# New prologue and epilogue order for the two-phase software pipeline, with chunk work split into products and values and the first weight splits moved into the first norm

A Trainium2 kernel in raw Bass, reviewed for correctness before it was run.

## The reference

~~~python
import numpy as np
import jax
import jax.numpy as jnp
def _softmax(x, axis=-1):
    return jax.nn.softmax(x, axis=axis)
def _gelu(x):
    return jax.nn.gelu(x, approximate=True)
def _silu(x):
    return jax.nn.silu(x)
def _sigmoid(x):
    return jax.nn.sigmoid(x)
def _layernorm(x, axis=-1, eps=1e-05):
    m = jnp.mean(x, axis=axis, keepdims=True)
    v = jnp.var(x, axis=axis, keepdims=True)
    return (x - m) / jnp.sqrt(v + eps)
def _scatter_add(tgt, idx, src, axis=0):
    return tgt.at[idx].add(src)
def _segment_sum(src, seg, n):
    return jax.ops.segment_sum(src, seg, n)
kernel_name = 'mk_macaron_d1_jaxref_r4_c984bd'
def setup_inputs(seed: int=0):
    np.random.seed(seed)
    _w = jnp.asarray
    def _L0_attn_setup():
        import jax, jax.numpy as jnp
        import numpy as np
        B, T, C, H = (8, 512, 256, 16)
        S = C // H
        LN_EPS = 1e-05
        key = jax.random.key(seed)
        ks = jax.random.split(key, 12)
        w = lambda k: jax.random.normal(k, (C, C), dtype=jnp.float32) * 0.02
        return {'x': jax.random.normal(ks[0], (B, T, C), dtype=jnp.float32), 'time_mix_k': jax.random.uniform(ks[1], (1, 1, C), dtype=jnp.float32), 'time_mix_v': jax.random.uniform(ks[2], (1, 1, C), dtype=jnp.float32), 'time_mix_r': jax.random.uniform(ks[3], (1, 1, C), dtype=jnp.float32), 'time_decay': -jax.random.uniform(ks[4], (H, S), minval=0.1, maxval=5.0, dtype=jnp.float32), 'time_first': jax.random.uniform(ks[5], (H, S), dtype=jnp.float32), 'Wk': w(ks[6]), 'Wv': w(ks[7]), 'Wr': w(ks[8]), 'Wo': w(ks[9]), 'ln_g': jnp.ones((C,), jnp.float32), 'ln_b': jnp.zeros((C,), jnp.float32)}
    _L0_attn_in = _L0_attn_setup()
    def _L0_ffn_setup():
        import jax, jax.numpy as jnp
        import numpy as np
        H = 256
        I = 128
        E = 8
        TOP_K = 2
        N_SHARED = 2
        SHARED_I = I * N_SHARED
        SCALE = 2.5
        NORM_TOPK = True
        B, S = (2, 256)
        def _swiglu(x, wg, wu, wd):
            g = x @ wg.T
            u = x @ wu.T
            return jax.nn.silu(g) * u @ wd.T
        key = jax.random.key(seed)
        ks = jax.random.split(key, 8)
        std = 0.02
        return {'hidden_states': jax.random.normal(ks[0], (B, S, H), jnp.float32), 'gate_weight': jax.random.normal(ks[1], (E, H), jnp.float32) * std, 'w_gate': jax.random.normal(ks[2], (E, I, H), jnp.float32) * std, 'w_up': jax.random.normal(ks[3], (E, I, H), jnp.float32) * std, 'w_down': jax.random.normal(ks[4], (E, H, I), jnp.float32) * std, 'ws_gate': jax.random.normal(ks[5], (SHARED_I, H), jnp.float32) * std, 'ws_up': jax.random.normal(ks[6], (SHARED_I, H), jnp.float32) * std, 'ws_down': jax.random.normal(ks[7], (H, SHARED_I), jnp.float32) * std}
    _L0_ffn_in = _L0_ffn_setup()
    _d = {'L0_attn_x': _L0_attn_in['x'], 'L0_attn_time_mix_k': _L0_attn_in['time_mix_k'], 'L0_attn_time_mix_v': _L0_attn_in['time_mix_v'], 'L0_attn_time_mix_r': _L0_attn_in['time_mix_r'], 'L0_attn_time_decay': _L0_attn_in['time_decay'], 'L0_attn_time_first': _L0_attn_in['time_first'], 'L0_attn_Wk': _L0_attn_in['Wk'], 'L0_attn_Wv': _L0_attn_in['Wv'], 'L0_attn_Wr': _L0_attn_in['Wr'], 'L0_attn_Wo': _L0_attn_in['Wo'], 'L0_attn_ln_g': _L0_attn_in['ln_g'], 'L0_attn_ln_b': _L0_attn_in['ln_b'], 'L0_ffn_gate_weight': _L0_ffn_in['gate_weight'], 'L0_ffn_w_gate': _L0_ffn_in['w_gate'], 'L0_ffn_w_up': _L0_ffn_in['w_up'], 'L0_ffn_w_down': _L0_ffn_in['w_down'], 'L0_ffn_ws_gate': _L0_ffn_in['ws_gate'], 'L0_ffn_ws_up': _L0_ffn_in['ws_up'], 'L0_ffn_ws_down': _L0_ffn_in['ws_down']}
    _x0 = _d['L0_attn_x']
    _d['L0_attn_x'] = jax.random.normal(jax.random.fold_in(jax.random.key(seed), 1), (16, 512, 256), dtype=_x0.dtype)
    del _x0
    return _d
def reference(L0_attn_x, L0_attn_time_mix_k, L0_attn_time_mix_v, L0_attn_time_mix_r, L0_attn_time_decay, L0_attn_time_first, L0_attn_Wk, L0_attn_Wv, L0_attn_Wr, L0_attn_Wo, L0_attn_ln_g, L0_attn_ln_b, L0_ffn_gate_weight, L0_ffn_w_gate, L0_ffn_w_up, L0_ffn_w_down, L0_ffn_ws_gate, L0_ffn_ws_up, L0_ffn_ws_down):
    def _L0_attn_ref(x, time_mix_k, time_mix_v, time_mix_r, time_decay, time_first, Wk, Wv, Wr, Wo, ln_g, ln_b):
        import jax, jax.numpy as jnp
        import numpy as np
        B, T, C, H = (8, 512, 256, 16)
        S = C // H
        LN_EPS = 1e-05
        Bx, Tx, Cx = x.shape
        xx = jnp.pad(x, ((0, 0), (1, 0), (0, 0)))[:, :-1]
        xk = x * time_mix_k + xx * (1 - time_mix_k)
        xv = x * time_mix_v + xx * (1 - time_mix_v)
        xr = x * time_mix_r + xx * (1 - time_mix_r)
        proj = lambda z, W: jnp.einsum('btc,dc->btd', z, W).reshape(Bx, Tx, H, S)
        k = proj(xk, Wk)
        v = proj(xv, Wv)
        r = proj(xr, Wr)
        kv = k * v
        decay = jnp.exp(time_decay)
        def step(state, inp):
            kv_t, r_t = inp
            state = kv_t + decay * state
            o = r_t * (time_first * kv_t + state)
            return (state, o)
        kvT = jnp.swapaxes(kv, 0, 1)
        rT = jnp.swapaxes(r, 0, 1)
        _, outT = jax.lax.scan(step, jnp.zeros((Bx, H, S), x.dtype), (kvT, rT))
        out = jnp.swapaxes(outT, 0, 1).reshape(Bx, Tx, Cx)
        mu = out.mean(-1, keepdims=True)
        var = out.var(-1, keepdims=True)
        out = (out - mu) / jnp.sqrt(var + LN_EPS) * ln_g + ln_b
        return jnp.einsum('btc,dc->btd', out, Wo)
    def _L0_ffn_ref(hidden_states, gate_weight, w_gate, w_up, w_down, ws_gate, ws_up, ws_down):
        import jax, jax.numpy as jnp
        import numpy as np
        H = 256
        I = 128
        E = 8
        TOP_K = 2
        N_SHARED = 2
        SHARED_I = I * N_SHARED
        SCALE = 2.5
        NORM_TOPK = True
        B, S = (2, 256)
        def _swiglu(x, wg, wu, wd):
            g = x @ wg.T
            u = x @ wu.T
            return jax.nn.silu(g) * u @ wd.T
        b, s, h = hidden_states.shape
        x = hidden_states.reshape(-1, h)
        shared_out = _swiglu(x, ws_gate, ws_up, ws_down)
        logits = x.astype(jnp.float32) @ gate_weight.astype(jnp.float32).T
        scores = jax.nn.sigmoid(logits)
        topk_w, topk_idx = jax.lax.top_k(scores, TOP_K)
        if TOP_K > 1 and NORM_TOPK:
            topk_w = topk_w / (topk_w.sum(-1, keepdims=True) + 1e-20)
        topk_w = topk_w * SCALE
        onehot = jax.nn.one_hot(topk_idx, E, dtype=topk_w.dtype)
        combine = jnp.einsum('tk,tke->te', topk_w, onehot)
        g = jnp.einsum('th,eih->tei', x, w_gate)
        u = jnp.einsum('th,eih->tei', x, w_up)
        hmid = jax.nn.silu(g) * u
        y = jnp.einsum('tei,ehi->teh', hmid, w_down)
        routed_out = jnp.einsum('te,teh->th', combine, y)
        out = (routed_out + shared_out).reshape(b, s, h)
        return out
    x = L0_attn_x
    x = x + 0.5 * _L0_ffn_ref(_layernorm(x, axis=-1), L0_ffn_gate_weight, L0_ffn_w_gate, L0_ffn_w_up, L0_ffn_w_down, L0_ffn_ws_gate, L0_ffn_ws_up, L0_ffn_ws_down)
    x = x + _L0_attn_ref(_layernorm(x, axis=-1), L0_attn_time_mix_k, L0_attn_time_mix_v, L0_attn_time_mix_r, L0_attn_time_decay, L0_attn_time_first, L0_attn_Wk, L0_attn_Wv, L0_attn_Wr, L0_attn_Wo, L0_attn_ln_g, L0_attn_ln_b)
    x = x + 0.5 * _L0_ffn_ref(_layernorm(x, axis=-1), L0_ffn_gate_weight, L0_ffn_w_gate, L0_ffn_w_up, L0_ffn_w_down, L0_ffn_ws_gate, L0_ffn_ws_up, L0_ffn_ws_down)
    return x
_drawn_inputs = setup_inputs
def setup_inputs(seed=0):
    import zlib
    import numpy as np
    out = dict(_drawn_inputs(seed))
    spreads = {'L0_attn_ln_g': (1.0, 0.2), 'L0_attn_ln_b': (0.0, 0.1)}
    factors = {'L0_ffn_gate_weight': 3.372,
     'L0_ffn_w_gate': 2.924,
     'L0_ffn_w_up': 2.887,
     'L0_ffn_w_down': 2.89,
     'L0_ffn_ws_gate': 3.501,
     'L0_ffn_ws_up': 3.46,
     'L0_ffn_ws_down': 3.463}
    for name, (base, spread) in spreads.items():
        noise = np.random.default_rng([zlib.crc32(name.encode()), seed]).standard_normal(out[name].shape)
        drawn = base * np.exp(spread * noise) if base else spread * noise
        out[name] = jnp.asarray(drawn.astype(out[name].dtype))
    for name, factor in factors.items():
        out[name] = (out[name] * factor).astype(out[name].dtype)
    return out
~~~

## The kernel before

This version passed the check below.

Parts that the change does not touch are left out, as marked.

~~~python
from contextlib import ExitStack
import concourse.bass as bass
from concourse import mybir
F32 = mybir.dt.float32
F16 = mybir.dt.float16
U32 = mybir.dt.uint32
ALU = mybir.AluOpType
ACT = mybir.ActivationFunctionType
P = 128
EPS = 1e-5
TOPK = 2
ROUTE_SCALE = 2.5
W_SCALE = 256.0
W_UNSCALE = 1.0 / W_SCALE
STEPS = 20
HALF = STEPS // 2
def upto(s, per=1, part=0):
    i, off = s
    return i * per + (off * per + part + 1)
def residuals(phase, s, n_seq):
    i, off = s
    if phase == "A":
        return 2 if isinstance(i, int) and i + off == 0 else i * 4 + off * 4
    return min(4 * (i + off) + 6, 4 * n_seq) if isinstance(i, int) else i * 4 + (off * 4 + 6)
def step_tables(n_chunks, n_shared):
    pe_mid = {0: [("r_proj", -1)], 2: [("scan_turn", -1)], 4: [("turn", -1, "o2")],
# ... lines 27 to 40 left out
    dve_pre = {0: [("scan", -1, 1)], 1: [("receptance", -1)],
# ... lines 42 to 44 left out
               12: [("stats", 0, "2")], 13: [("norm", 0, "2")], 14: [("shift_diff", 0)],
               15: [("mix", 0, 0), ("mix", 0, 1)], 16: [("mix", 0, 2), ("mix", 0, 3)],
               17: [("mix_lo", 0, 2), ("mix_lo", 0, 3)],
               18: [("kv", 0, 0), ("mix", 0, 4), ("mix", 0, 5)],
               19: [("kv", 0, 1), ("mix_lo", 0, 4), ("mix_lo", 0, 5)]}
    dve_post = {0: [("bonus", -1, 0), ("bonus", -1, 1)], 1: [("residual", -2, "B")],
                3: [("norm", -1, "o")], 4: [("stats", 1, "1")], 5: [("out_residual", -1)],
                6: [("norm", -1, "3")], 7: [("norm", 1, "1")],
                8: [("top2", -1, "B")], 9: [("combine", -1, "B")], 11: [("residual", 0, "A")], 12: [("top2", 1, "A")],
                14: [("combine", 1, "A")],
                16: [("mix_lo", 0, 0), ("mix_lo", 0, 1)],
                19: [("scan", 0, 0)]}
    tables = {e: [] for e in ("pe", "act", "dve", "pool", "sp")}
    for k in range(STEPS):
        f, c = ("A", k) if k < HALF else ("B", k - HALF)
        seq = 0 if f == "A" else -1
        back = {n: (("A", k - n, 0) if k - n < HALF else ("B", k - n - HALF, -1)) if k >= n
                else ("B", HALF + k - n, -2) for n in (1, 2)}
        pe = [("gate_up", seq, f, c)]
        pe += pe_mid.get(k, []) + [("down", back[2][2], back[2][0], back[2][1])] + pe_post.get(k, [])
        tables["pe"].append(pe)
        last = (back[1][2], back[1][0], back[1][1])
        tables["act"].append([("hidden_hi", *last)] + act_pre.get(k, []) + [("silu", seq, f, c)]
                             + act_post.get(k, []))
        weigh = [("weigh", seq, f, c)] if c >= n_shared else []
        tables["dve"].append([("hidden_lo", *last)] + dve_pre.get(k, []) + [("gated", seq, f, c)]
                             + weigh + dve_post.get(k, []))
        tables["pool"].append({3: [("rstd", -1, "o")], 4: [("rstd", 1, "1")], 6: [("rstd", -1, "3")],
                               8: [("route_exp", -1, "B")], 12: [("rstd", 0, "2"),
                               ("route_exp", 1, "A")]}.get(k, []))
        tables["sp"].append({1: [("load_norm", 1), ("store", -2)],
                             10: [("spread", -1, "B")], 11: [("load", 1)],
                              16: [("spread", 1, "A")]}.get(k, []))
    return tables
def program(nc, x, w_chunks, w_attn, w_router, channels, comb_dram, out):
    NSEQ, T, C = x.shape
    NCH = w_chunks.shape[0]
    KC = C // P
    NT = T // P
    NE = w_router.shape[2]
    NSH = NCH - NE
    GU = 2 * KC * P
    assert NCH == HALF and T == 512 and C == 256
    MIX_K, MIX_V, MIX_R, DECAY, FIRST, LN_G, LN_B = range(7)
    WAHEAD = 3
    HBUF = 5
    assert NCH % HBUF == 0 and NCH % 2 == 0
    PHASE = {"1": "A", "3": "B"}
    tables = step_tables(NCH, NSH)
    KINDS = {"gate_up": "chunk", "silu": "chunk", "gated": "chunk",
             "weigh": "chunk", "hidden_hi": "hidden", "hidden_lo": "hidden", "down": "down",
             "residual": "residual"}
    START, STOP, LAST = 1, NSEQ - 2, NSEQ - 1
    def kind(what, off):
        return KINDS.get(what, "prep" if off == 1 else "chain")
    ALL = ("chunk", "hidden", "down", "residual", "prep", "chain")
    FFN = ("chunk", "hidden", "down")
    REST = ("residual", "prep", "chain")
    prologue = [(-1, k, ALL) for k in range(STEPS)] + [(0, k, ALL) for k in range(HALF)]
    prologue += [(0, k, ("prep",)) for k in (10, 11, 12)]
    prologue += [(0, 10, ("hidden",)), (1, 0, ("chunk",)), (0, 10, ("down", "chain"))]
    prologue += [(0, k, ("prep",)) for k in (13, 14)]
    prologue += [(1, 1, FFN), (0, 11, ("down", "residual", "chain"))]
    prologue += [(0, k, ("prep",)) for k in range(15, STEPS)]
    chain = [(0, k, ("residual", "chain")) for k in range(12, STEPS)]
    chain += [(1, k, REST) for k in range(HALF)]
    for c in range(2, HALF):
        prologue.append((1, c, FFN))
        prologue += chain[len(chain) * (c - 2) // (HALF - 2):len(chain) * (c - 1) // (HALF - 2)]
    epilogue = [(STOP, k, ALL) for k in range(HALF, STEPS)] + [(LAST, k, ALL) for k in range(HALF)]
    chain = [(LAST, k, REST) for k in range(HALF, STEPS)]
    chain += [(LAST + 1, k, REST if k != 1 else ("prep", "chain")) for k in range(7)]
    for c in range(HALF):
        epilogue.append((LAST, HALF + c, FFN))
        epilogue += chain[len(chain) * c // HALF:len(chain) * (c + 1) // HALF]
    epilogue += [(LAST + 1, k, REST) for k in range(7, HALF)]
    epilogue += [(LAST + 1, 0, ("hidden",)), (LAST + 1, 10, ALL), (LAST + 1, 0, ("down",)),
                 (LAST + 1, 11, ALL), (LAST + 1, 1, ("down", "residual"))]
    epilogue += [(LAST + 1, k, ALL) for k in range(12, STEPS)]
    epilogue += [(LAST + 2, k, ALL) for k in range(2)]
    loop = [(0, k) for k in range(HALF, STEPS)] + [(1, k) for k in range(HALF)]
    def live(i, off):
        return not isinstance(i, int) or 0 <= i + off < NSEQ
    def walk(eng, table, do):
        def steps(some):
            for i, k, kinds in some:
                for what, off, *args in table[k]:
                    if live(i, off) and kind(what, off) in kinds:
                        do[what]((i, off), *args)
        steps(prologue)
        with eng.Fori(START, STOP) as i:
            for later, k in loop:
                for what, off, *args in table[k]:
                    do[what]((i, off + later), *args)
        steps(epilogue)
    def whole_stream(table):
        order = prologue + [(i + later, k, ALL) for i in range(START, STOP) for later, k in loop]
        for i, k, kinds in order + epilogue:
            for what, off, *args in table[k]:
                if live(i, off) and kind(what, off) in kinds:
                    yield what, i + off, args
    OUT_BANK, RING = 0, (2, 3, 4, 5, 6, 7)
    USES = {"gate_up": 2, "turn": 2, "scan_turn": 2, "out_proj": 2, "kv_proj": 2, "r_proj": 2,
            "router": 1, "router_turn": 1}
    PASSED = {"router_turn": 2}
    banks, before, held = {}, {}, {}
    n_ring = 0
    for what, seq, args in whole_stream(tables["pe"]):
        for b in range(USES.get(what, 0)):
            bank = RING[n_ring % len(RING)]
            n_ring += 1
            banks[what, *args, b, seq] = bank
            if bank in held:
                t, s = held[bank]
                before[what, *args, b, seq] = (t, s - seq)
            held[bank] = ((what, *args, b), seq)
        n_ring += PASSED.get(what, 0)
    IN_LOOP = NSEQ // 2
    assert all(banks[t] == banks[*t[:-1], IN_LOOP + 1] and before[t] == before[*t[:-1], IN_LOOP + 1]
               for t in banks if t[-1] == IN_LOOP)
    def at(s):
        i, off = s
        return i + off if isinstance(i, int) else IN_LOOP
    def bank_of(s, *task_b):
        return banks[*task_b, at(s)]
    with ExitStack() as ctx:
        def sb(name, shape, dt=F32):
            return ctx.enter_context(nc.sbuf_tensor(name, shape, dt))
        def sem(name):
            return ctx.enter_context(nc.semaphore(name))
        ps = ctx.enter_context(nc.psum_tensor("ps", [P, 8, 512], F32))
        w_hi = sb("w_hi", [P, NCH, GU + C], F16)
        w_lo = sb("w_lo", [P, NCH, GU + C], F16)
        a_hi = sb("a_hi", [P, 4, KC, C], F16)
        a_lo = sb("a_lo", [P, 4, KC, C], F16)
# ... lines 180 to 183 left out
        decay = sb("decay", [P, KC])
        arena = sb("arena", [P, NCH * (GU + C) + 4 * KC * C])
        w_stage = arena[:, 0:NCH * (GU + C)].rearrange("p (c n) -> p c n", c=NCH)
        a_stage = arena[:, NCH * (GU + C):].rearrange("p (a k n) -> p a k n", a=4, k=KC)
        mix32 = arena[:, 0:6 * T].rearrange("p (j t) -> p j t", j=6)
        def tile_at(n):
# ... lines 190 to 203 left out
        LNS = ("1", "2", "o", "3")
# ... lines 205 to 236 left out
        AT_ONCE = 2
        spread_t = {f: sb(f"spread_t{f}", [P, NE, T]) for f in "AB"}
        w_in = [sem(f"w_in{c}") for c in range(NCH)]
        attn_in, router_in, chan_in = sem("attn_in"), sem("router_in"), sem("chan_in")
        x_in, x_norm_in, stored = sem("x_in"), sem("x_norm_in"), sem("stored")
# ... lines 242 to 279 left out
        def x2_of(s):
            return x_norm if at(s) == LAST else x2
        def own_wait(eng, signal, value):
            eng.wait_ge(consts, 2)
            eng.wait_ge(signal, value)
        def silu_before(s, f, c):
            i, off = s
            if c >= 2:
                return s, f, c - 2
            prev, other = ((i, off - 2), "B") if f == "A" else ((i, off + 1), "A")
            if live(i, prev[1]):
                return prev, other, c + NCH - 2
            return ((i, off - 1), f, c + NCH - 2) if live(i, off - 1) else (None, f, c)
        def released(task, s):
            what, *args, b = task
            if what == "gate_up":
                f, c = args
                return (silu_done, gated_done)[b][f], upto(s, NCH, c)
            if what == "turn":
                n = args[0]
# ... lines 300 to 317 left out
        def _(sp):
            x_tok = x.rearrange("s (j p) c -> s p j c", p=P)
            out_tok = out.rearrange("s (j p) c -> s p j c", p=P)
            def load_next(s):
                i, off = s
                if isinstance(i, int) and i + off == 0:
                    return
                sp.wait_ge(residual_done, residuals("A", (i, off - 1), NSEQ))
# ... lines 326 to 330 left out
            def load_norm(s):
                i, off = s
                if isinstance(i, int) and i + off == 0:
                    return
                sp.wait_ge(norm_done["1"], i + off)
# ... lines 336 to 345 left out
            sp.dma_start(r_stage[:], w_router).then_inc(router_in, 16)
            for c in range(0, NCH):
                sp.dma_start(w_stage[:, c, :], w_chunks[c]).then_inc(w_in[c], 16)
            sp.dma_start(x0[:], x_tok[0]).then_inc(x_in, 16)
# ... lines 350 to 380 left out
        def _(pe):
            def bank_free(s, *task_b):
                if (*task_b, at(s)) in before:
                    task, rel = before[(*task_b, at(s))]
                    pe.wait_ge(*released(task, (s[0], s[1] + rel)))
                return bank_of(s, *task_b)
            def three(out_ap, hi_w, lo_w, hi_x, lo_x, first, last, lone):
                nc.tensor.matmul(out_ap, hi_w, hi_x, start=first, stop=False, skip_group_check=lone)
                nc.tensor.matmul(out_ap, lo_w, hi_x, start=False, stop=False, skip_group_check=lone)
                return nc.tensor.matmul(out_ap, hi_w, lo_x, start=False, stop=last,
                                        skip_group_check=lone)
            def gate_up(s, f, c):
                i, off = s
                if c == 0:
                    pe.wait_ge(turned_lo["1" if f == "A" else "3"], upto(s, KC, KC - 1))
                if f == "A" and isinstance(i, int) and i + off == 0:
                    pe.wait_ge(w_split, c + 2)
                for b, done in ((0, gate_done), (1, up_done)):
                    bank = bank_free(s, "gate_up", f, c, b)
                    for k in range(KC):
                        cols = slice(k * 2 * P + b * P, k * 2 * P + (b + 1) * P)
                        mm = three(ps[:, bank, :], w_hi[:, c, cols], w_lo[:, c, cols],
                                   xh[f][:, k, :], xl[f][:, k, :], k == 0, k == KC - 1, False)
                    mm.then_inc(done[f], 1)
            def down(s, f, c):
                i, off = s
                pe.wait_ge(lo_done[f], upto(s, NCH, c))
                if c == 0 and not (f == "A" and isinstance(i, int) and i + off == 0):
                    if f == "A":
                        pe.wait_ge(residual_done, i * 4 + (off * 4 - 2))
                    else:
                        v = i * 4 + (off * 4 + 4)
                        pe.wait_ge(residual_done, min(v, 4 * NSEQ - 2) if isinstance(i, int) else v)
                b = c % HBUF
                for j in range(NT):
                    tok = slice(j * P, (j + 1) * P)
                    half = ps[:, OUT_BANK + j // 2, (j % 2) * C:(j % 2 + 1) * C]
                    wh, wl = w_hi[:, c, GU:], w_lo[:, c, GU:]
                    nc.tensor.matmul(half, hid_h[:, b, tok], wh, start=(c == 0 and j % 2 == 0),
                                     stop=False, skip_group_check=True)
                    nc.tensor.matmul(half, hid_h[:, b, tok], wl, start=False, stop=False,
                                     skip_group_check=True)
                    mm = nc.tensor.matmul(half, hid_l[:, b, tok], wh, start=False,
                                          stop=(c == NCH - 1 and j % 2 == 1), skip_group_check=True)
                mm.then_inc(down_done[f], 1)
            def turn(s, n):
# ... lines 427 to 447 left out
            def first_attn(s):
                if isinstance(s[0], int) and sum(s) == 0:
                    pe.wait_ge(w_split, NCH + 2)
            def r_proj(s):
                pe.wait_ge(mix_lo_done, upto(s, 6, 5))
# ... lines 453 to 465 left out
            def out_proj(s):
                pe.wait_ge(o_lo_done, upto(s, KC, KC - 1))
                for b in range(2):
                    bank = bank_free(s, "out_proj", b)
                    for j in range(2):
                        tok = slice((2 * b + j) * P, (2 * b + j + 1) * P)
                        half = ps[:, bank, j * C:(j + 1) * C]
                        for k in range(KC):
                            nc.tensor.matmul(half, oh[:, k, tok], a_hi[:, 3, k, :],
                                             start=(k == 0 and j == 0), stop=False,
                                             skip_group_check=True)
                            nc.tensor.matmul(half, oh[:, k, tok], a_lo[:, 3, k, :], start=False,
                                             stop=False, skip_group_check=True)
                            mm = nc.tensor.matmul(half, ol[:, k, tok], a_hi[:, 3, k, :], start=False,
                                                  stop=(k == KC - 1 and j == 1),
                                                  skip_group_check=True)
                    mm.then_inc(out_proj_done, 1)
            def router(s, f):
                pe.wait_ge(turned_lo["1" if f == "A" else "3"], upto(s, KC, KC - 1))
                if f == "A" and isinstance(s[0], int) and sum(s) == 0:
                    pe.wait_ge(w_split, 1)
                bank = bank_free(s, "router", f, 0)
                for j in range(NT):
                    tok = slice(j * P, (j + 1) * P)
                    cell = ps[:, bank, j * NE:(j + 1) * NE]
                    for k in range(KC):
                        nc.tensor.matmul(cell, xh[f][:, k, tok], r_hi[:, k, :],
                                         start=(j == 0 and k == 0), stop=False, skip_group_check=True)
                        nc.tensor.matmul(cell, xh[f][:, k, tok], r_lo[:, k, :], start=False,
                                         stop=False, skip_group_check=True)
                        mm = nc.tensor.matmul(cell, xl[f][:, k, tok], r_hi[:, k, :], start=False,
                                              stop=(j == NT - 1 and k == KC - 1),
                                              skip_group_check=True)
                mm.then_inc(router_done[f], 1)
# ... lines 500 to 507 left out
            walk(pe, tables["pe"], {
                "gate_up": gate_up, "down": down, "turn": turn,
                "kv_proj": kv_proj, "r_proj": r_proj, "scan_turn": scan_turn, "out_proj": out_proj,
                "router": router, "router_turn": router_turn})
        @block.scalar
        def _(act):
            act.dma_start(chan[:], channels).then_inc(chan_in, 16)
            def split_weights(c):
                if c < 0:
                    act.wait_ge(router_in, 16)
                    nc.scalar.activation(r_hi[:], r_stage[:], ACT.Copy, scale=W_SCALE)\
                        .then_inc(w_hi_done, 1)
                elif c < NCH:
                    act.wait_ge(w_in[c], 16)
                    nc.scalar.activation(w_hi[:, c, :], w_stage[:, c, :], ACT.Copy, scale=W_SCALE)\
                        .then_inc(w_hi_done, 1)
                else:
                    act.wait_ge(attn_in, 16)
                    nc.scalar.activation(a_hi[:], a_stage, ACT.Copy, scale=W_SCALE)\
                        .then_inc(w_hi_done, 1)
            def silu(s, f, c):
                if f == "A" and isinstance(s[0], int) and sum(s) == 0:
                    if c + WAHEAD <= NCH:
                        split_weights(c + WAHEAD)
                act.wait_ge(gate_done[f], upto(s, NCH, c))
                last, lf, lc = silu_before(s, f, c)
                if last is not None:
                    act.wait_ge(gated_done[lf], upto(last, NCH, lc))
                nc.scalar.activation(silu_t[:, c % 2, :], ps[:, bank_of(s, "gate_up", f, c, 0), :],
                                     ACT.Silu, scale=W_UNSCALE).then_inc(silu_done[f], 1)
            def hidden_hi(s, f, c):
                if c < NSH:
                    act.wait_ge(gated_done[f], upto(s, NCH, c))
                else:
                    act.wait_ge(weigh_done[f], upto(s, NE, c - NSH))
                b = c % HBUF
# ... lines 544 to 581 left out
            nc.scalar.activation(silu_t[:, 1, 0:1], ident[:, 0:1], ACT.Silu)
            for c in range(-1, WAHEAD):
                split_weights(c)
            act.wait_ge(chan_in, 16)
            walk(act, tables["act"], {
                "silu": silu, "hidden_hi": hidden_hi, "x_hi": x_hi, "mix_in": mix_in,
                "mix_hi": mix_hi, "k_copy": k_copy, "r_copy": r_copy, "o_copy": o_copy,
                "o_affine": o_affine, "o_hi": o_hi, "router_turned": router_turned})
        @block.vector
        def _(dve):
            v = nc.vector
            def split_weights(c):
                dve.wait_ge(w_hi_done, c + 2)
                if c < 0:
                    hi, lo, full = r_hi[:], r_lo[:], r_stage[:]
                elif c < NCH:
                    hi, lo, full = w_hi[:, c, :], w_lo[:, c, :], w_stage[:, c, :]
                else:
                    flat = "p a k n -> p (a k n)"
                    hi, lo, full = (a_hi[:].rearrange(flat), a_lo[:].rearrange(flat),
                                    a_stage.rearrange(flat))
                v.scalar_tensor_tensor(out=lo, in0=full, scalar=W_SCALE, in1=hi, op0=ALU.mult,
                                       op1=ALU.subtract).then_inc(w_split, 1)
            def gated(s, f, c):
                if f == "A" and isinstance(s[0], int) and sum(s) == 0:
                    if c + WAHEAD <= NCH:
                        split_weights(c + WAHEAD)
                dve.wait_ge(silu_done[f], upto(s, NCH, c))
                dve.wait_ge(up_done[f], upto(s, NCH, c))
                to = hid if c < NSH else gated_t
                v.scalar_tensor_tensor(out=to[:, c % 2, :], in0=ps[:, bank_of(s, "gate_up", f, c, 1), :],
                                       scalar=W_UNSCALE, in1=silu_t[:, c % 2, :], op0=ALU.mult,
                                       op1=ALU.mult).then_inc(gated_done[f], 1)
            def weigh(s, f, c):
                dve.wait_ge(gated_done[f], upto(s, NCH, c))
                dve.wait_ge(spread_in[f][(c - NSH) // AT_ONCE], upto(s, 16, 15))
                v.tensor_tensor(hid[:, c % 2, :], gated_t[:, c % 2, :],
                                spread_t[f][:, c - NSH, :], ALU.mult)\
                    .then_inc(weigh_done[f], 1)
            def hidden_lo(s, f, c):
                dve.wait_ge(hi_done[f], upto(s, NCH, c))
                b = c % HBUF
                v.tensor_tensor(hid_l[:, b, :], hid[:, c % 2, :], hid_h[:, b, :], ALU.subtract)\
                    .then_inc(lo_done[f], 1)
            def residual(s, f):
                i, off = s
                dve.wait_ge(down_done[f], upto(s, NCH, NCH - 1))
                if f == "A":
                    dve.wait_ge(x_in, upto(s, 16, 15))
                else:
                    dve.wait_ge(x2_done, upto(s, 2, 1))
                    if not (isinstance(i, int) and i + off == 0):
                        dve.wait_ge(stored, i * 16 + off * 16)
                src, dst = (x0, x1) if f == "A" else (x2_of(s), x3)
                for b in range(2):
                    v.scalar_tensor_tensor(
                        out=dst[:, 2 * b:2 * b + 2, :].rearrange("p j c -> p (j c)"),
                        in0=ps[:, OUT_BANK + b, :], scalar=0.5 * W_UNSCALE,
                        in1=src[:, 2 * b:2 * b + 2, :].rearrange("p j c -> p (j c)"),
                        op0=ALU.mult, op1=ALU.add).then_inc(residual_done, 1)
            def stats(s, n):
                of_all = upto(s) if isinstance(s[0], int) else dve.to_reg(upto(s))
                if n == "1":
                    dve.wait_ge(x_norm_in, upto(s, 16, 15))
                elif n == "2":
                    dve.wait_ge(residual_done, residuals("A", s, NSEQ))
                elif n == "o":
                    dve.wait_ge(o_copied, upto(s, 2, 1))
                else:
                    dve.wait_ge(x2_done, upto(s, 2, 1))
                x_in_ln = x2_of(s) if n == "3" else ln_in[n]
                for j in range(NT):
                    ins = v.bn_stats(out=stat[n][:, j, :], in_=x_in_ln[:, j, :])
                ins.then_inc(stats_done[n], 1)
                own_wait(dve, stats_done[n], of_all)
                for j in range(NT):
                    ins = v.bn_aggr(out=mean_var[n][:, j, :], in_=stat[n][:, j, :])
                ins.then_inc(moments_done[n], 1)
            def norm(s, n):
                dve.wait_ge(moments_done[n], upto(s))
                dve.wait_ge(rstd_done[n], upto(s))
                x_in_ln = x2_of(s) if n == "3" else ln_in[n]
                for j in range(NT):
                    ins = v.tensor_scalar(normed[n][:, j, :], x_in_ln[:, j, :],
                                          mean_var[n][:, j, 0:1], rstd_t[n][:, j:j + 1],
                                          ALU.subtract, ALU.mult)
                ins.then_inc(norm_done[n], 1)
            def x_lo(s, n, m):
                dve.wait_ge(turned_hi[n], upto(s, KC, m))
                v.tensor_tensor(xl[PHASE[n]][:, m, :], ps[:, bank_of(s, "turn", n, m), :],
                                xh[PHASE[n]][:, m, :], ALU.subtract).then_inc(turned_lo[n], 1)
            def shift_diff(s):
                dve.wait_ge(mix_in_done, upto(s, KC, KC - 1))
                v.tensor_tensor(diff, shifted[:, :, 1:T + 1], shifted[:, :, 0:T], ALU.subtract)\
                    .then_inc(diff_done, 1)
            def mix(s, j):
                which, m = divmod(j, KC)
                dve.wait_ge(diff_done, upto(s))
                v.scalar_tensor_tensor(out=mix32[:, j, :], in0=diff[:, m, :],
                                       scalar=chan[:, MIX_K + which, m:m + 1],
                                       in1=shifted[:, m, 0:T], op0=ALU.mult, op1=ALU.add)\
                    .then_inc(mix_done, 1)
            def mix_lo(s, j):
                dve.wait_ge(mix_hi_done, upto(s, 6, j))
                v.tensor_tensor(mix_l[:, j, :], mix32[:, j, :], mix_h[:, j, :], ALU.subtract)\
                    .then_inc(mix_lo_done, 1)
            def kv(s, m):
                dve.wait_ge(k_copied, upto(s, KC, m))
                dve.wait_ge(v_done, upto(s, KC, m))
                v.scalar_tensor_tensor(out=kv_sb[:, m, :], in0=ps[:, bank_of(s, "kv_proj", m, 1), :],
                                       scalar=W_UNSCALE, in1=k_sb[:, m, :], op0=ALU.mult,
                                       op1=ALU.mult).then_inc(kv_done, 1)
            def scan(s, m):
                dve.wait_ge(kv_done, upto(s, KC, m))
                v.tensor_tensor_scan(state[:, m, :], decay[:, m:m + 1].to_broadcast([P, T]),
                                     kv_sb[:, m, :], 0.0, ALU.mult, ALU.add).then_inc(scan_done, 1)
            def bonus(s, m):
                dve.wait_ge(scan_done, upto(s, KC, m))
                v.scalar_tensor_tensor(out=state[:, m, :], in0=kv_sb[:, m, :],
                                       scalar=chan[:, FIRST, m:m + 1], in1=state[:, m, :],
                                       op0=ALU.mult, op1=ALU.add).then_inc(bonus_done, 1)
            def receptance(s):
                dve.wait_ge(bonus_done, upto(s, KC, KC - 1))
                dve.wait_ge(r_copied, upto(s, KC, KC - 1))
                v.tensor_tensor(state, state, r_sb, ALU.mult).then_inc(mixed_done, 1)
            def o_lo(s, m):
                dve.wait_ge(o_hi_done, upto(s, KC, m))
                v.tensor_tensor(ol[:, m, :], o_aff[:, m, :], oh[:, m, :], ALU.subtract)\
                    .then_inc(o_lo_done, 1)
            def out_residual(s):
                for b in range(2):
                    dve.wait_ge(out_proj_done, upto(s, 2, b))
                    v.scalar_tensor_tensor(
                        out=x2_of(s)[:, 2 * b:2 * b + 2, :].rearrange("p j c -> p (j c)"),
                        in0=ps[:, bank_of(s, "out_proj", b), :], scalar=W_UNSCALE,
                        in1=x1[:, 2 * b:2 * b + 2, :].rearrange("p j c -> p (j c)"),
                        op0=ALU.mult, op1=ALU.add).then_inc(x2_done, 1)
            def top2(s, f):
                dve.wait_ge(router_done[f], upto(s))
                v.tensor_scalar(logits[f][:].rearrange("p j e -> p (j e)"),
                                ps[:, bank_of(s, "router", f, 0), 0:NT * NE], W_UNSCALE, None, ALU.mult)\
                    .then_inc(logits_out[f], 1)
                own_wait(dve, logits_out[f], upto(s))
                for j in range(NT):
                    ins = v.max(out=best[f][:, j, :], in_=logits[f][:, j, :])
                ins.then_inc(max_done[f], 1)
                own_wait(dve, max_done[f], upto(s))
                for j in range(NT):
                    ins = v.max_index(out=best_at[f][:, j, :], in_max=best[f][:, j, :],
                                      in_values=logits[f][:, j, :])
                ins.then_inc(top2_done[f], 1)
            def combine(s, f):
                all_ = [P, NT, TOPK, NE]
                dve.wait_ge(exp_done[f], upto(s))
                v.tensor_scalar(p_one[:], p_exp[f][:], 1.0, None, ALU.add).then_inc(comb_step[f], 1)
                v.tensor_tensor(chosen[:], experts[:],
                                best_at[f][:, :, 0:TOPK].unsqueeze(3).to_broadcast(all_),
                                ALU.is_equal).then_inc(comb_step[f], 1)
                dve.wait_ge(comb_step[f], upto(s, 8, 0))
                v.reciprocal(score[:], p_one[:]).then_inc(comb_step[f], 1)
                dve.wait_ge(comb_step[f], upto(s, 8, 2))
                v.tensor_tensor(score_sum[:], score[:, :, 0], score[:, :, 1], ALU.add)\
                    .then_inc(comb_step[f], 1)
                dve.wait_ge(comb_step[f], upto(s, 8, 3))
                v.tensor_scalar(score_eps[:], score_sum[:], 1e-20, None, ALU.add)\
                    .then_inc(comb_step[f], 1)
                dve.wait_ge(comb_step[f], upto(s, 8, 4))
                v.reciprocal(score_inv[:], score_eps[:]).then_inc(comb_step[f], 1)
                dve.wait_ge(comb_step[f], upto(s, 8, 5))
                v.scalar_tensor_tensor(out=share[:], in0=score[:], scalar=ROUTE_SCALE,
                                       in1=score_inv[:].unsqueeze(2).to_broadcast([P, NT, TOPK]),
                                       op0=ALU.mult, op1=ALU.mult).then_inc(comb_step[f], 1)
                dve.wait_ge(comb_step[f], upto(s, 8, 6))
                v.tensor_tensor(chosen_w[:], chosen[:],
                                share[:].unsqueeze(3).to_broadcast(all_), ALU.mult)\
                    .then_inc(comb_step[f], 1)
                dve.wait_ge(comb_step[f], upto(s, 8, 7))
                v.tensor_tensor(comb[:], chosen_w[:, :, 0, :], chosen_w[:, :, 1, :], ALU.add)\
                    .then_inc(comb_done[f], 1)
            for e in range(NE):
                v.memset(experts[:, :, :, e], float(e))
            for c in range(-1, WAHEAD):
                split_weights(c)
            dve.wait_ge(consts, 2)
            walk(dve, tables["dve"], {
                "gated": gated, "weigh": weigh, "hidden_lo": hidden_lo, "residual": residual,
                "stats": stats, "norm": norm, "x_lo": x_lo, "shift_diff": shift_diff, "mix": mix,
                "mix_lo": mix_lo, "kv": kv, "scan": scan, "bonus": bonus, "receptance": receptance,
                "o_lo": o_lo, "out_residual": out_residual, "top2": top2, "combine": combine})
def kernel(**inputs):
    import numpy as np
    import concourse.bacc as bacc
    from concourse.bass_utils import run_bass_kernel_spmd
    a = {k: np.asarray(v) for k, v in inputs.items()}
    C = a["L0_attn_x"].shape[-1]
    KC = C // P
    def lhs(w):
        return w.T.reshape(KC, P, -1).transpose(1, 0, 2)
    chunks = []
    shared = a["L0_ffn_ws_gate"].shape[0] // P
    for c in range(shared):
        rows = slice(c * P, (c + 1) * P)
        chunks.append((a["L0_ffn_ws_gate"][rows], a["L0_ffn_ws_up"][rows],
                       a["L0_ffn_ws_down"][:, rows]))
    for e in range(a["L0_ffn_w_gate"].shape[0]):
        chunks.append((a["L0_ffn_w_gate"][e], a["L0_ffn_w_up"][e], a["L0_ffn_w_down"][e]))
    w_chunks = np.stack([
        np.concatenate([np.concatenate([lhs(g), lhs(u)], axis=2).reshape(P, -1), d.T], axis=1)
        for g, u, d in chunks])
    w_attn = np.stack([lhs(a[f"L0_attn_{n}"]) for n in ("Wk", "Wv", "Wr", "Wo")], axis=1)
    channels = np.stack([a[f"L0_attn_{n}"].reshape(KC, P).T for n in (
        "time_mix_k", "time_mix_v", "time_mix_r", "time_decay", "time_first", "ln_g", "ln_b")],
        axis=1)
    arrays = {"x": a["L0_attn_x"], "w_chunks": w_chunks, "w_attn": w_attn,
              "w_router": lhs(a["L0_ffn_gate_weight"]), "channels": channels}
    arrays = {f"in_{k}_dram": np.ascontiguousarray(v) for k, v in arrays.items()}
    nc = bacc.Bacc("TRN2", target_bir_lowering=False, num_devices=1)
    args = [nc.dram_tensor(k, v.shape, mybir.dt.from_np(v.dtype), kind="ExternalInput").ap()
            for k, v in arrays.items()]
    out = nc.dram_tensor("out_0_dram", a["L0_attn_x"].shape, F32, kind="ExternalOutput").ap()
    comb_dram = {f: nc.dram_tensor(f"comb{f}", [a["L0_ffn_w_gate"].shape[0], a["L0_attn_x"].shape[1]],
                                   F32).ap() for f in "AB"}
    program(nc, *args, comb_dram, out)
    r = run_bass_kernel_spmd(nc, [arrays], core_ids=[0])
    return r.results[0]["out_0_dram"]
~~~

## The change

The change aims to shorten the pipeline's fill and drain. Chunk work is split into "products" (the PE matmuls) and "values" (silu, gated, weigh). `beside` then issues a chunk's products, a slice of the attention chain from `BESIDE`, and only afterwards the values, so that PE has work while the other engines run the chain. The first sequence's gate/up starts earlier in the prologue. The Vector engine's first weight splits move around the first layer norm, so that statistics need not wait for weight loads.

~~~diff
--- before.py
+++ after.py
@@ -90,38 +90,38 @@
     HBUF = 5
     assert NCH % HBUF == 0 and NCH % 2 == 0
     PHASE = {"1": "A", "3": "B"}
     tables = step_tables(NCH, NSH)
-    KINDS = {"gate_up": "chunk", "silu": "chunk", "gated": "chunk",
-             "weigh": "chunk", "hidden_hi": "hidden", "hidden_lo": "hidden", "down": "down",
+    KINDS = {"gate_up": "products", "silu": "values", "gated": "values", "weigh": "values",
+             "hidden_hi": "hidden", "hidden_lo": "hidden", "down": "down",
              "residual": "residual"}
     START, STOP, LAST = 1, NSEQ - 2, NSEQ - 1
+    BESIDE = ([12], [13], [14, 15], [16, 17], [18, 19, 0, 1], [2, 3], [4], [5], [6], [7, 8, 9])
     def kind(what, off):
         return KINDS.get(what, "prep" if off == 1 else "chain")
-    ALL = ("chunk", "hidden", "down", "residual", "prep", "chain")
-    FFN = ("chunk", "hidden", "down")
+    FFN = ("products", "values", "hidden", "down")
     REST = ("residual", "prep", "chain")
-    prologue = [(-1, k, ALL) for k in range(STEPS)] + [(0, k, ALL) for k in range(HALF)]
-    prologue += [(0, k, ("prep",)) for k in (10, 11, 12)]
-    prologue += [(0, 10, ("hidden",)), (1, 0, ("chunk",)), (0, 10, ("down", "chain"))]
-    prologue += [(0, k, ("prep",)) for k in (13, 14)]
-    prologue += [(1, 1, FFN), (0, 11, ("down", "residual", "chain"))]
-    prologue += [(0, k, ("prep",)) for k in range(15, STEPS)]
-    chain = [(0, k, ("residual", "chain")) for k in range(12, STEPS)]
-    chain += [(1, k, REST) for k in range(HALF)]
-    for c in range(2, HALF):
-        prologue.append((1, c, FFN))
-        prologue += chain[len(chain) * (c - 2) // (HALF - 2):len(chain) * (c - 1) // (HALF - 2)]
+    ALL = FFN + REST
+    def beside(iteration, first, chain_of, last, kinds_of):
+        with_chunk = BESIDE
+        assert len(with_chunk) == NCH
+        order = []
+        for c, steps in enumerate(with_chunk):
+            order.append((iteration, first + c, ("products",)))
+            order += [(chain_of + (k < HALF), k, kinds_of(k)) for k in steps if k >= HALF or k <= last]
+            order.append((iteration, first + c, ("values", "hidden", "down")))
+        return order
+    prologue = [(-1, k, ALL) for k in range(13)] + [(0, 0, ALL)]
+    prologue += [(-1, k, ALL) for k in range(13, STEPS)] + [(0, k, ALL) for k in range(1, HALF)]
+    prologue += [(0, 10, ("prep",)), (0, 10, ("hidden", "down")), (0, 11, ("prep",)),
+                 (0, 12, ("prep",)), (0, 11, ("down", "residual"))]
+    prologue += [(0, k, ("prep",)) for k in range(13, STEPS)]
+    prologue += beside(1, 0, 0, 9, lambda k: REST if k < HALF else ("chain",))
     epilogue = [(STOP, k, ALL) for k in range(HALF, STEPS)] + [(LAST, k, ALL) for k in range(HALF)]
-    chain = [(LAST, k, REST) for k in range(HALF, STEPS)]
-    chain += [(LAST + 1, k, REST if k != 1 else ("prep", "chain")) for k in range(7)]
-    for c in range(HALF):
-        epilogue.append((LAST, HALF + c, FFN))
-        epilogue += chain[len(chain) * c // HALF:len(chain) * (c + 1) // HALF]
-    epilogue += [(LAST + 1, k, REST) for k in range(7, HALF)]
-    epilogue += [(LAST + 1, 0, ("hidden",)), (LAST + 1, 10, ALL), (LAST + 1, 0, ("down",)),
-                 (LAST + 1, 11, ALL), (LAST + 1, 1, ("down", "residual"))]
-    epilogue += [(LAST + 1, k, ALL) for k in range(12, STEPS)]
+    epilogue += [(LAST, 10, ("hidden", "down")), (LAST, 11, ("down", "residual"))]
+    epilogue += beside(LAST, HALF, LAST, 9, lambda k: REST if k != 1 else ("prep", "chain"))
+    epilogue += [(LAST + 1, 0, ("hidden", "down")), (LAST + 1, 1, ("down", "residual"))]
+    epilogue += [(LAST + 1, k, ALL) for k in range(HALF, STEPS)]
     epilogue += [(LAST + 2, k, ALL) for k in range(2)]
     loop = [(0, k) for k in range(HALF, STEPS)] + [(1, k) for k in range(HALF)]
     def live(i, off):
         return not isinstance(i, int) or 0 <= i + off < NSEQ
@@ -657,16 +657,22 @@
                 for j in range(NT):
                     ins = v.bn_aggr(out=mean_var[n][:, j, :], in_=stat[n][:, j, :])
                 ins.then_inc(moments_done[n], 1)
             def norm(s, n):
+                if n == "1" and at(s) == 0:
+                    for c in range(-1, 1):
+                        split_weights(c)
                 dve.wait_ge(moments_done[n], upto(s))
                 dve.wait_ge(rstd_done[n], upto(s))
                 x_in_ln = x2_of(s) if n == "3" else ln_in[n]
                 for j in range(NT):
                     ins = v.tensor_scalar(normed[n][:, j, :], x_in_ln[:, j, :],
                                           mean_var[n][:, j, 0:1], rstd_t[n][:, j:j + 1],
                                           ALU.subtract, ALU.mult)
                 ins.then_inc(norm_done[n], 1)
+                if n == "1" and at(s) == 0:
+                    for c in range(1, WAHEAD):
+                        split_weights(c)
             def x_lo(s, n, m):
                 dve.wait_ge(turned_hi[n], upto(s, KC, m))
                 v.tensor_tensor(xl[PHASE[n]][:, m, :], ps[:, bank_of(s, "turn", n, m), :],
                                 xh[PHASE[n]][:, m, :], ALU.subtract).then_inc(turned_lo[n], 1)
@@ -759,10 +765,8 @@
                 v.tensor_tensor(comb[:], chosen_w[:, :, 0, :], chosen_w[:, :, 1, :], ALU.add)\
                     .then_inc(comb_done[f], 1)
             for e in range(NE):
                 v.memset(experts[:, :, :, e], float(e))
-            for c in range(-1, WAHEAD):
-                split_weights(c)
             dve.wait_ge(consts, 2)
             walk(dve, tables["dve"], {
                 "gated": gated, "weigh": weigh, "hidden_lo": hidden_lo, "residual": residual,
                 "stats": stats, "norm": norm, "x_lo": x_lo, "shift_diff": shift_diff, "mix": mix,
~~~

## The check

The check is the build for the chip, then a run in the instruction-level simulator with its race detector on. The run must end, and the outputs must be finite and agree with the reference within bounds. The ways it can end:

A. it passes
B. a data race: two accesses to the same memory (SBUF, PSUM or DRAM) that nothing orders, a PSUM bank conflict among them
C. a semaphore race: a wait that different increments can meet, or an increment or clear that is not ordered with a wait and can change what the wait sees
D. deadlock or hang: instructions wait on each other for ever, whether the build finds the cycle, the simulator stops, or the run times out
E. NaN or inf turns up in an output or on the way
F. wrong values: finite, but they differ from the reference by more than the check allows
G. a read of memory that was never written or still holds another tile's data, or an access out of bounds
H. the build refuses the kernel: no space, an operand or instruction that the hardware rules do not allow, or a check of the builder such as low-precision accumulation
I. the chip stops the program with an error

## The review, before the run

**Weight splits.** `norm` runs once with `n == "1" and at(s) == 0`, at (-1, 7). A loop index maps to `IN_LOOP` = 8, so the loop never re-enters this code. `w_split` still counts -1, 0, 1, 2, then 3 from `gated(0,A,0)`. `gate_up` waits for `c + 2`, and ACT's own splits do not depend on DVE. Safe.

**Early (0, 0, ALL).** It needs `turned_lo["1"]`, whose producers must precede `top2` at step 12. `weigh` starts at chunk 2, after the spread at (-1, 16). Safe as far as the shown lines tell.

**Prologue counts.** Hidden A9 and downs A8, A9 of sequence 0 run once, at (0,10) and (0,11). Hidden at (1,0) is B9 of sequence -1 and is not live. `down(1,A,0)` waits for `residual_done` 2, already produced. `silu_before` falls back to A of sequence 0. Safe.

**Entry to the loop.** The PE ring order ends gate_up A9, then steps 7, 8, 9. In the loop, gate_up A9 sits between steps 8 and 9. A loop `bank_free` waits for the steady-state holder, and the assert compares only sequences 8 and 9. The old tail had the same PE order, but silu/gated A9 came before the step 7–9 chain. `turned_lo["3"]` therefore covered them on DVE. Now they come after it, so the first loop gate_up may reuse an A9 bank that silu or gated has not read. The hidden table lines decide this, so it stays doubtful.

**Epilogue, sequence 15 (least trust).** The new line `(LAST, 10, ("hidden", "down")), (LAST, 11, ("down", "residual"))` runs hidden A9, down A8, down A9 and residual A. Then `beside(LAST, HALF, ...)` appends `(iteration, first + c, ("values", "hidden", "down"))` for c = 0 and 1, which is (15,10) and (15,11) again.
- At k = 10, `back[1]` is ("A", 9, 0) and `back[2]` is ("A", 8, 0). At k = 11, `back[2]` is ("A", 9, 0). All are live.
- So `hidden_hi(15,A,9)`, `hidden_lo(15,A,9)`, `down(15,A,8)` and `down(15,A,9)` are all issued twice.

*`hid_h` slot 4.* The second `hidden_hi` waits only for old `weigh_done["A"]`. It is already met. It rewrites `hid_h[:, 4]` while the first `hidden_lo` (released by `hi_done["A"]` = 160) and the first down A9 read it. Nothing makes ACT wait for either reader.

*`OUT_BANK`.* The first down A9 raises `down_done["A"]` to 160 and starts the residual's PSUM read. PE then issues gate_up B0 and the second down A8, which waits only for `lo_done["A"]` 159. It writes both output banks with no wait on `residual_done`. The Trainium skill's PSUM page says PE and VectorE must not meet in one bank and quadrant, and only a semaphore could keep them apart here.

The extra increments (hi 161, lo 161, down 162) come in order on one engine each, and phase A never uses them again. Down B0 restarts the banks with `start`, so the stray sums alone would not survive.

**Lost chain work.** `BESIDE` starts at step 12, and (15,10) and (15,11) no longer carry "chain". Step 10 of SP holds `("spread", -1, "B")`, so the spread for sequence 14 is never issued. `weigh(14,B,2)` waits for `spread_in["B"][0]` ≥ 14·16+16 = 240, but 14 spreads give 224. SP goes on to `store` of sequence 14, which needs `residual_done` 62 and so these same chunks. That is a certain hang if execution gets there.

**Order of failures.** The duplicates sit at c = 0 and c = 1 of `beside`. The stuck `weigh` sits at c = 2. The unordered accesses execute first, so the race detector should report before the simulator stalls.

**Numerics, shapes, space.** Operations, dtypes and allocations are unchanged.

A 2%, B 62%, C 3%, D 28%, E 1%, F 2%, G 1%, H 1%, I 0%.
Forecast: B.

## The result

The version failed with a data race.

~~~text
PsumBankConflict: PSUM bank conflict (core 0): PE WRITE(ps) and the earlier Activation READ(ps) both use PSUM bank 6, partitions 0-31, and nothing orders them: the earlier instruction is Activation instruction #79 and engine PE is only synchronized with Activation instructions through #77. Two engines may not access one 2048-byte PSUM bank within the same 32-partition quadrant at the same time, reads included and whether or not their bytes overlap (here partitions 0-127 on Activation and 0-127 on PE): the bank is one single-ported RAM per partition and the hardware does not arbitrate. On trn2 the NEFF runs to completion and NRT reports TRAINIUM_NC_ERROR_TYPE_PSUM_COLLISION (NRT_EXEC_COMPLETED_WITH_ERR, code 1004), a colliding read can return corrupted data and a colliding Activation or DVE write is mostly dropped; measured for every pairing of a PE write, an Activation read or write and a DVE read or write in one block, clean across quadrants and across banks. Order the two with a semaphore wait, or put them on different banks. (neuron-cc's scheduler fences such pairs, in a pass concourse does not run; Tile serializes the accesses to each PSUM bank.)
Prior Instruction I-3488 : ACT Activation wait:S[gated_doneA]>=18 out=[dt.float32@silu_t_set+512:[[1024, 128], [1, 512]]] in=[dt.float32@ps_set+3072:[[4096, 128], [1, 512]], 0, 0.00390625, 0] func=ActivationFunctionType.Silu  update:S[silu_doneA]++1
Current Instruction I-1049 :  PE Matmult wait:S[silu_doneA]>=R[PE_tmp_1046] out=[dt.float32@ps_set+3072:[[4096, 128], [1, 512]]] in=[dt.float16@xhB_set:[[1024, 128], [1, 512]], dt.float16@w_hi_set+128:[[7680, 128], [1, 128]]] start_tensor_calc=True stop_tensor_calc=False tile_size=(128, 128) tile_position=(0, 0) 
~~~

## The repair

A later version passed the same check. Against the failing version:

~~~diff
--- before.py
+++ after.py
@@ -89,42 +89,41 @@
     WAHEAD = 3
     HBUF = 5
     assert NCH % HBUF == 0 and NCH % 2 == 0
     PHASE = {"1": "A", "3": "B"}
     tables = step_tables(NCH, NSH)
     KINDS = {"gate_up": "products", "silu": "values", "gated": "values", "weigh": "values",
              "hidden_hi": "hidden", "hidden_lo": "hidden", "down": "down",
              "residual": "residual"}
     START, STOP, LAST = 1, NSEQ - 2, NSEQ - 1
-    BESIDE = ([12], [13], [14, 15], [16, 17], [18, 19, 0, 1], [2, 3], [4], [5], [6], [7, 8, 9])
+    BESIDE_FIRST = ([12], [13], [14, 15], [16, 17], [18, 19, 0, 1], [2, 3, 4], [5, 6], [7], [8], [9])
+    BESIDE_LAST = ([12], [13], [14, 15], [16, 17], [18, 19, 0, 1], [2, 3], [4], [5], [6], [7, 8, 9])
     def kind(what, off):
         return KINDS.get(what, "prep" if off == 1 else "chain")
     FFN = ("products", "values", "hidden", "down")
     REST = ("residual", "prep", "chain")
     ALL = FFN + REST
-    def beside(iteration, first, chain_of, last, kinds_of):
-        with_chunk = BESIDE
-        assert len(with_chunk) == NCH
+    def beside(iteration, first, chain_of, steps_beside, kinds_of):
         order = []
-        for c, steps in enumerate(with_chunk):
+        for c, steps in enumerate(steps_beside):
             order.append((iteration, first + c, ("products",)))
-            order += [(chain_of + (k < HALF), k, kinds_of(k)) for k in steps if k >= HALF or k <= last]
-            order.append((iteration, first + c, ("values", "hidden", "down")))
+            order += [(chain_of + (k < HALF), k, kinds_of(k)) for k in steps]
+            order.append((iteration, first + c, ("values", "hidden", "down")[:c + 1]))
         return order
     prologue = [(-1, k, ALL) for k in range(13)] + [(0, 0, ALL)]
     prologue += [(-1, k, ALL) for k in range(13, STEPS)] + [(0, k, ALL) for k in range(1, HALF)]
     prologue += [(0, 10, ("prep",)), (0, 10, ("hidden", "down")), (0, 11, ("prep",)),
                  (0, 12, ("prep",)), (0, 11, ("down", "residual"))]
     prologue += [(0, k, ("prep",)) for k in range(13, STEPS)]
-    prologue += beside(1, 0, 0, 9, lambda k: REST if k < HALF else ("chain",))
+    prologue += beside(1, 0, 0, BESIDE_FIRST, lambda k: REST if k < HALF else ("chain",))
     epilogue = [(STOP, k, ALL) for k in range(HALF, STEPS)] + [(LAST, k, ALL) for k in range(HALF)]
-    epilogue += [(LAST, 10, ("hidden", "down")), (LAST, 11, ("down", "residual"))]
-    epilogue += beside(LAST, HALF, LAST, 9, lambda k: REST if k != 1 else ("prep", "chain"))
+    epilogue += [(LAST, 10, ("hidden", "down", "chain")), (LAST, 11, ("down", "residual"))]
+    epilogue += beside(LAST, HALF, LAST, BESIDE_LAST, lambda k: REST if k != 1 else ("prep", "chain"))
     epilogue += [(LAST + 1, 0, ("hidden", "down")), (LAST + 1, 1, ("down", "residual"))]
     epilogue += [(LAST + 1, k, ALL) for k in range(HALF, STEPS)]
     epilogue += [(LAST + 2, k, ALL) for k in range(2)]
     loop = [(0, k) for k in range(HALF, STEPS)] + [(1, k) for k in range(HALF)]
     def live(i, off):
         return not isinstance(i, int) or 0 <= i + off < NSEQ
     def walk(eng, table, do):
         def steps(some):
             for i, k, kinds in some:
@@ -154,18 +153,22 @@
             bank = RING[n_ring % len(RING)]
             n_ring += 1
             banks[what, *args, b, seq] = bank
             if bank in held:
                 t, s = held[bank]
                 before[what, *args, b, seq] = (t, s - seq)
             held[bank] = ((what, *args, b), seq)
         n_ring += PASSED.get(what, 0)
     IN_LOOP = NSEQ // 2
+    for later, k in loop:
+        for what, off, *args in tables["pe"][k]:
+            for b in range(USES.get(what, 0)):
+                assert len({before[what, *args, b, i + later + off] for i in range(START, STOP)}) == 1
     assert all(banks[t] == banks[*t[:-1], IN_LOOP + 1] and before[t] == before[*t[:-1], IN_LOOP + 1]
                for t in banks if t[-1] == IN_LOOP)
     def at(s):
         i, off = s
         return i + off if isinstance(i, int) else IN_LOOP
     def bank_of(s, *task_b):
         return banks[*task_b, at(s)]
     with ExitStack() as ctx:
         def sb(name, shape, dt=F32):
~~~

## Which parts matter

Each of these was run through the same check:

- only the part of the repair at lines 163 to 163 (from `assert all(banks[t] == banks[*t[:-1], IN_LOOP + 1] and before[t] == be`) of the failing version: was refused by the build ("AssertionError:  /   line 812, in kernel: program(nc, *args, comb_dram, out) /   line 166, in program: assert len({before[what, *args, b, i + later + off] for i in range(START, STOP)}) == 1")
- the repair without its part at lines 163 to 163 (from `assert all(banks[t] == banks[*t[:-1], IN_LOOP + 1] and before[t] == be`) of the failing version: passed the check

## Why

**Naming the two instructions.** The earlier one is an ACT `ACT.Silu` that waits `gated_doneA>=18`. In `silu_before`, `c >= 2` gives chunk `c - 2`, and `upto` makes 10·s + (c − 2) + 1 = 18. That gives sequence 1, phase A, chunk 9. The output offset 512 in `silu_t` agrees with an odd chunk. It reads bank 6, the gate bank (b = 0) of A9.

The later one is a PE matmul with operand `xhB` and weights at `w_hi_set+128`. By `k * 2 * P + b * P` this is chunk 0, k = 0, b = 1: the up half of `gate_up` B0. Its wait value is a register, so it is loop code. After the prologue, the first B0 is sequence 0's, in trip i = 1.

**Why the wait is too weak.** Inside the loop, `bank_free` looks up `before` at `IN_LOOP` = 8, so trip 1 gets the steady-state holder of the bank. The old assert compares only sequences 8 and 9.

- The prologue's last ring uses on PE are A9 and then chain steps 7, 8, 9, from `BESIDE`'s last entry `[7, 8, 9]`. The loop runs step 7 behind A7, step 8 behind A8 and step 9 behind A9.
- The ring has six banks. If A9's gate is one lap before B0's up, the slots between are A9 up, steps 7–9 and B0 gate, so steps 7–9 take three slots.
- In loop order, the holder six slots back must be a phase-A gate, since the wait is on `silu_doneA`. A9 would have covered the reported silu, so with three slots in steps 7–9, none of them passed over through `PASSED`, it can only be A8's gate.
- For trip 1 that wait is 1·10 + 9 = 19. The silu of A9 raises the count to 20.

This is inferred, because the PE tables are left out. It agrees with the message: PE is synchronised through Activation #77, and the silu is #79.

**Why the earlier version escaped.** Its prologue also put steps 7, 8, 9 behind chunk 9: 18 chain entries over eight chunks give `chain[15:18]`. But `(1, c, FFN)` issued silu and gated of A9 before those steps. `gate_up` B0 also waits for `turned_lo["3"]`, whose producers run in that chain, and this most likely supplied the missing order. The change moved `"values"` behind the chain, and that cover went.

**The repair.** `BESIDE_FIRST` ends `[7], [8], [9]`, so the last lap of the ring before the loop has the loop's own order. The A8 wait then names the true holder. This is a cure, since the steady-state wait becomes correct for trip 1.

The new assert demands one `before` value over all trips. Added alone, it made the build refuse the failing version, which shows that a holder does differ between trips. The repair without it passed, so it is a guard and not the cure. `BESIDE_FIRST` alone: not run.

**Lines unrelated to this message.** `("values", "hidden", "down")[:c + 1]` removes the second issue of hidden A9, down A8 and down A9 of sequence 15. `"chain"` at `(LAST, 10, ...)` restores the spread of sequence 14. Without it, `weigh` would wait for 240 while 14 spreads give 224. Both are real defects by reading, but they lie after the loop and no run reached or isolated them. Dropping `last` changes nothing, since `k <= 9` always held. The weight splits in `norm` and the early `(0, 0, ALL)` stay in the passing version.

**Not settled.** The exact ring slots of steps 7, 8 and 9, what Activation #77 is, and which epilogue defect would have failed next.

## On a chip

It could do harm on a chip: nothing holds the PE write back until ACT has read the gate values, so silu of A9 may read overwritten or corrupted data, and a true overlap raises the collision error, which does not itself stop the run. By reading, the missing spread of sequence 14 would later stall this version in the epilogue. This rests on the code, the tool message and the Trainium skill's PSUM page, which measured a PE write against a ScalarE read in one bank and quadrant. Whether the two would overlap in time in this kernel was not run.

## The review in hindsight

The letter was right, and the paragraph "Entry to the loop" held the actual fault. It saw that loop waits use the steady-state holder, that the assert checks only sequences 8 and 9, that the old tail had the same PE order, and that "values" now follow the chain so `turned_lo["3"]` no longer covers them. It left this open because the PE tables are not printed, which is fair.

The flaw is in the ranking. "Epilogue, sequence 15 (least trust)" and "The unordered accesses execute first" compare the epilogue defects only with each other. The loop's first trip runs before any epilogue line, so the loop entry should have headed the order of failures and carried part of the weight of B.

The review already had the facts that the visible code gives: `BESIDE` ends in `[7, 8, 9]`, the loop pairs step k with chunk k, and nothing checks `before` for trip 1. The duplicated hidden and down work and the missing spread were read correctly. The repair edits those lines too, though no run shows either one failing.

## What to carry to other kernels

When a loop's waits are computed from one steady-state trip, check that the code before the loop leaves every ring slot with the holder that this trip assumes. An assertion over all trips, as in the repair, finds the mismatch at build time. When consumers are moved later on one engine, look for waits that were too weak and held only because the consumers stood before something that was waited for. When several faults are found, rank them by when they execute.
